# A change to a kernel

A Trainium2 kernel in raw Bass. Each change is traced through the code before it is run; then its result is given, and at the end why.

## The inputs

From the reference program:

~~~python
kernel_name = 'mk_adaln_d1_jaxref_r8_7c14a1'
~~~

The reference program's inputs, by name, type and shape:

~~~text
L0_attn_x: float32 [8, 512, 128]
L0_attn_A: float32 [64, 64]
L0_attn_Bw: float32 [64, 128]
L0_attn_Bb: float32 [64]
L0_attn_Cw: float32 [128, 64]
L0_attn_Cb: float32 [128]
L0_attn_Dw: float32 [128, 128]
L0_attn_Db: float32 [128]
L0_attn_W_ih: float32 [384, 128]
L0_attn_b_ih: float32 [384]
L0_attn_W_hh: float32 [384, 128]
L0_attn_b_hh: float32 [384]
L0_attn_proj_w: float32 [128, 128]
L0_attn_proj_b: float32 [128]
L0_attn_gate_w: float32 [2, 128]
L0_attn_gate_b: float32 [2]
L0_ffn_gate_w: float32 [8, 128]
L0_ffn_w1: float32 [8, 128, 512]
L0_ffn_b1: float32 [8, 512]
L0_ffn_w2: float32 [8, 512, 128]
L0_ffn_b2: float32 [8, 128]
L0_c: float32 [8, 128]
L0_wmod: float32 [128, 768]
~~~

## The kernel

This version passes the check below. Parts that the changes do not touch are left out, as marked.

~~~python
import concourse.bass as bass
from concourse import mybir
from contextlib import ExitStack
F32 = mybir.dt.float32
BF16 = mybir.dt.bfloat16
I32 = mybir.dt.int32
U32 = mybir.dt.uint32
ALU = mybir.AluOpType
ACT = mybir.ActivationFunctionType
AX = mybir.AxisListType
P = 128
B = 8
T = 16
NT = 32
SSM = 64
E = 8
FC = 4
EPS = 1e-5
BANK = 512
COLS = 64
S_WIDE = 64
KB = 3
W_HH, W_IH, W_B, W_DG = 0, 3 * P, 6 * P, 7 * P
W_PROJ = W_DG + P + 2
W_ROUTE = W_PROJ + P
W_MOD = W_ROUTE + E
W_ALL = W_MOD + 6 * P
BI_ALL = 2 * P + 2
CB_N, CB_IH, CB_HH = 0, 2, 5
CB_ALL = 8
C_ID, C_SCORE = 0, P
C_ALL = C_SCORE + E
Y_S, Y_G, Y_R = 0, P, P + 2
SEED_STEPS = 5
WG_R, WG_Z, WG_N, WG_M = 0, P, 2 * P, 3 * P
WG_PARTS = 4
BIAS_STEPS = 9
SIZE = [6, 7, 7, 7, 5]
NG = len(SIZE)
FIRST = [sum(SIZE[:k]) for k in range(NG)]
GMAX = max(SIZE)
SMAX = GMAX + E - 1
SLOT0 = [sum(SIZE[:k]) + k * (E - 1) for k in range(NG + 1)]
NSLOT = SLOT0[NG]
LAST = FIRST[-1]
NLAST = SIZE[-1] + E - 1
SIDE = 2 * P + 1
NO_TOKEN = 4194304.0
DISPATCH_STEPS = 10
PLACE_STEPS = 5
ROUTE_STEPS = 6
BLOCKS = -(-(E * GMAX + E - 1) // FC) * FC
NBUF = 7
RING = 12
NO = 4
W_EXP = 2 * FC * P + FC + P
ENDED = (2, 2, 0, 0, 0, 0, 0, 0, 0, 1, 1, 0, 0, 0, 1, 0)
NEXT = (0, 0, 0, 0, 0, 0, 0, 1, 1, 0, 0, 1, 1, 1, 0, 0)
ROOM = 2
PICK = ("ABCXD", "BDCAX")
DVE_COST = (270, 215)
DVE_ROOM = (0, 0, 0, 215, 0, 270, 270, 0, 215, 0, 0, 0, 0, 270, 270, 215)
DVE_EARLY = {2: 15, 4: 15, 9: 23, 10: 23}
ACT_ROOM = (1, 1, 1, 1, 2, 1, 2, 1, 1, 1, 2, 2, 1, 1, 2, 2)
def taken(u):
    return (ENDED[u % T] if u >= T else 0) + (NEXT[u % T] if u < (NT - 1) * T else 0)
def group_of_tile(j):
    return max(k for k in range(NG) if FIRST[k] <= j)
FIXED0 = SLOT0[NG - 1]
EXTRA0 = FIXED0 + E
def fixed_expert(n):
    return n - FIXED0 if FIXED0 <= n < EXTRA0 else None
def turn(n):
    return n if n < FIXED0 else n - E
def slot_of_turn(q):
    return q if q < FIXED0 else q + E
def group_of_slot(n):
    return max(k for k in range(NG) if SLOT0[k] <= n)
LEFT_END = (NT + 1) * T + T
def last_tile(k):
    return FIRST[k] + SIZE[k] - 1
def place_at(j, n):
    if j == NT - 1:
        return (j + 2) * T - 1
    if n < 2:
        return (j + 2) * T - 1
    return (j + 2) * T + (n - 2 if j + 2 < NT else 0)
def dispatch_at(k, n):
    at = (last_tile(k) + 2) * T
    return at + (2 + n if at < NT * T else 12 + n // 2)
def scatter_at(j):
    if j == NT - 1:
        return (j + 2) * T - 1
    return (j + 2) * T + (4 if j + 2 < NT else 0)
def rows_at(k):
    return dispatch_at(k, DISPATCH_STEPS - 1) + 1
def order_of_units(k):
    first, end = SLOT0[k], SLOT0[k + 1]
# ... lines 99 to 110 left out
def schedule():
    at, on_act, ready, act_ops, dve_used, relu_open = {}, set(), {}, {}, {}, set()
    def may(event, u, place):
        return event in ready and ready[event] <= (u, place)
    def ok(unit, u, place, first):
        kind, n, h = unit
        new = n == first
        if kind == "X":
            return new or may(("C", n - 1, 0), u, place)
        if kind == "A":
            return may(("X", n, 0), u, place) and (new or (may(("C", n - 1, h), u, place) and ("D", n - 1, h) in ready))
        if kind == "C":
            return may(("A", n, h), u, place) and ("A", n, 1) in ready and (new or ("B", n - 1, h) in ready)
        if kind == "D":
            return may(("A", n, h), u, place) and (new or may(("B", n - 1, 1), u, place))
        return may(("C", n, h), u, place) and ("D", n, 1) in ready
    def dve_room(u):
        return 270 if u // T < DVE_EARLY.get(u % T, 0) else DVE_ROOM[u % T]
    def home(unit, u, place):
        kind, n, h = unit
        if kind == "D" or unit[0::2] == ("B", 0):
            return "PE"
        if (kind == "B" or kind != "X" and h) and dve_used.get(u, 0) + DVE_COST[kind == "B"] <= dve_room(u):
            return "DVE"
        if kind != "B" and act_ops.get(u + (place > 0), 0) < ACT_ROOM[(u + (place > 0)) % T]:
            return "ACT"
        return None
    u = 0
    for k in range(NG - 1):
        first, end = SLOT0[k], SLOT0[k + 1]
# ... lines 141 to 169 left out
    def room(u):
        return 2 if u < (NT + 1) * T or u > LEFT_END else 3
# ... lines 172 to 187 left out
def pre_steps():
    pre, rstd = {}, {}
    for j in range(1, NT):
        at = (j - 1) * T
        steps = (at + 2, at + 3, at + 4, at + 5) if j < 3 else (at - 7, at - 6, at, at + 1)
        for part, u in enumerate(steps):
            pre.setdefault(u, []).append((j, part))
        rstd.setdefault(steps[1], []).append(j)
    return pre, rstd
PRE_AT, RSTD_AT = pre_steps()
UNITS, ON_ACT, RELU_OPEN = schedule()
Y_STEP = {n: u for u, what in UNITS.items() for kind, n, second in what if kind == "B" and second}
Y_AT = {u: n for n, u in Y_STEP.items()}
# ... lines 201 to 214 left out
GATHER_AT, FINAL_AT = final_steps()
OUT_AT = {j: u + (0 if u + 2 > NT * T else 2 if u % T == 2 else 1) for j, u in FINAL_AT.items()}
TAIL = NT * T + 1
TAIL_X = TAIL + 1
X_STEP = {n: u for u, what in UNITS.items() for kind, n, second in what if kind == "X"}
U_END = max(max(FINAL_AT.values()), max(UNITS)) + 5
def side_at(j):
    return (j + 2) * T + (10 if j < NT - 1 else 3)
SIDE_LOADS = side_at(NT - 1) + 7
def adaln_kernel(nc, x, silu_in, weights, ssm_weights, w1, b1, w2, b2, col_bias, bias_a, bias_b,
                 bias_const, const, out):
    ctx = ExitStack()
    with ctx:
        def sb(name, shape, dt=F32):
            return ctx.enter_context(nc.sbuf_tensor(name, shape, dt))
        def bank(name):
            return ctx.enter_context(nc.psum_tensor(name, [P, 512], F32))
        def sem(name):
            return ctx.enter_context(nc.semaphore(name))
# ... lines 234 to 260 left out
        zeros = sb("zeros", [P, BANK])
# ... lines 262 to 300 left out
        before = sb("before", [P, P], BF16)
        count_i = sb("count_i", [P, 16], I32)
        count = sb("count", [P, 16])
        block_i = sb("block_i", [P, E * GMAX], I32)
        block_row = sb("block_row", [P, E, GMAX])
# ... lines 306 to 310 left out
        over = sb("over", [P, E, GMAX])
        n_slots = sb("n_slots", [P, E])
        end_slot = sb("end_slot", [P, E])
        pos_f = sb("pos_f", [P, 1])
        pos = sb("pos", [P, NT], U32)
        passed = sb("passed", [P, SMAX, E])
        ended = sb("ended", [P, SMAX, E])
        expert_f = sb("expert_f", [P, SMAX])
        first_f = sb("first_f", [P, SMAX])
        block_f = sb("block_f", [P, SMAX])
        expert = sb("expert", [P, NG, SMAX], I32)
        place = sb("place", [P, NG, SMAX], I32)
        side = sb("side", [P, SIZE[-1], SIDE])
        side_fill = sb("side_fill", [P, SIDE])
        side_last = sb("side_last", [P, NLAST, SIDE])
        token_i = sb("token_i", [P, NT], I32)
        row_i = sb("row_i", [P, 1], I32)
        token = sb("token", [P, NLAST], U32)
        y_last = sb("y_last", [P, NLAST, P])
        fin_last = sb("fin_last", [P, NLAST, P])
        o_last = sb("o_last", [P, NLAST, P])
        xs_last = sb("xs_last", [P, NSLOT - FIXED0, P])
        xs_sb = sb("xs_sb", [P, NBUF, P])
        xT = sb("xT", [P, 2, P])
        hid_a = sb("hid_a", [P, 2, P])
        hid_b = sb("hid_b", [P, 2, P])
        y_sb = sb("y_sb", [P, NBUF, P])
        yg = sb("yg", [P, 4, P])
        fin_g = sb("fin_g", [P, P])
        o_sb = sb("o_sb", [P, NO, P])
        nz_bank = [bank("nz_bank0"), bank("nz_bank1")]
        rs_bank = [bank("rs_bank0"), bank("rs_bank1")]
        hid_bank = [bank("hid_bank_a"), bank("hid_bank_b")]
        y_bank = bank("y_bank")
        work = bank("work")
        side_rows = nc.dram_tensor("side_rows", (BLOCKS * P, SIDE), F32)
        rows = [nc.dram_tensor(f"rows{g}", (BLOCKS * P, P), F32) for g in range(3)]
        c_loaded, s_loaded, m_loaded = sem("c_loaded"), sem("s_loaded"), sem("m_loaded")
        x0_loaded, w_loaded, x_loaded = sem("x0_loaded"), sem("w_loaded"), sem("x_loaded")
        bias_loaded = sem("bias_loaded")
        bias_step, ones_set, ws_cleared = sem("bias_step"), sem("ones_set"), sem("ws_cleared")
        ct_done, ct_ready = sem("ct_done"), sem("ct_ready")
        mod_filled, mod_taken, mod_copied, mod_step, mod_ready = (
            sem("mod_filled"), sem("mod_taken"), sem("mod_copied"), sem("mod_step"), sem("mod_ready"))
        s_ready, bank_filled, w_all_loaded = sem("s_ready"), sem("bank_filled"), sem("w_all_loaded")
        state_zeroed, zeros_set, ring_cleared = sem("state_zeroed"), sem("zeros_set"), sem("ring_cleared")
        s_hist_ready, wg_scaled = sem("s_hist_ready"), sem("wg_scaled")
        uw_ready, gates_raw = sem("uw_ready"), sem("gates_raw")
        in_filled, iz_filled = sem("in_filled"), sem("iz_filled")
        r_ready, z_ready, rn_ready = sem("r_ready"), sem("z_ready"), sem("rn_ready")
        sig_ready = sem("sig_ready")
        r_seeded, n_seeded, z_seeded, s_seeded, seed_step = (
            sem("r_seeded"), sem("n_seeded"), sem("z_seeded"), sem("s_seeded"), sem("seed_step"))
        pre_n_ready, hs_ready, tanh_ready, h_ready = (
# ... lines 365 to 368 left out
        y_filled, gates_ready, yr_ready, mix_ready = (
            sem("y_filled"), sem("gates_ready"), sem("yr_ready"), sem("mix_ready"))
        mixg_done, x1_ready, ln2_step = sem("mixg_done"), sem("x1_ready"), sem("ln2_step")
        h2_ready, h2T_filled, h2T_ready = sem("h2_ready"), sem("h2T_filled"), sem("h2T_ready")
        logits_filled, lmax_done, ld_ready, sp_ready = (
            sem("logits_filled"), sem("lmax_done"), sem("ld_ready"), sem("sp_ready"))
        route_step, prob_done, onehot_ready = sem("route_step"), sem("prob_done"), sem("onehot_ready")
        iota_set, tables_set = sem("iota_set"), sem("tables_set")
        rank_filled, placed, dispatch = sem("rank_filled"), sem("placed"), sem("dispatch")
        rows_zeroed = [sem(f"rows_zeroed{g}") for g in range(3)]
        scattered, xs_loaded = [sem(f"scattered{g}") for g in range(3)], [sem(f"xs_loaded{b}") for b in range(NBUF)]
        wx_loaded = [sem(f"wx_loaded{b}") for b in range(NBUF)]
        y_stored = [sem(f"y_stored{b}") for b in range(NBUF)]
        yg_loaded = [sem(f"yg_loaded{b}") for b in range(4)]
        x_filled, xT_ready = sem("x_filled"), sem("xT_ready")
        side_set, side_filled, side_gate, side_scattered = (
            sem("side_set"), sem("side_filled"), sem("side_gate"), sem("side_scattered"))
        side_loaded = [sem(f"side_loaded{b}") for b in range(NLAST)]
        out_step, out_ready, out_scattered = sem("out_step"), sem("out_ready"), sem("out_scattered")
        last_loaded = [sem(f"last_loaded{b}") for b in range(NSLOT - FIXED0)]
        w1a_ready, w1b_ready, relu_a_ready, relu_b_ready = (
            sem("w1a_ready"), sem("w1b_ready"), sem("relu_a_ready"), sem("relu_b_ready"))
        w2_done, y_ready, fin_step, o_ready, stored = (
            sem("w2_done"), sem("y_ready"), sem("fin_step"), sem("o_ready"),
            [sem(f"stored{b}") for b in range(NO)])
        def ge(eng, s, n):
            if n > 0:
                eng.wait_ge(s, n)
        def exists(tile):
            return 0 <= tile < NT
        def steps(step):
            for u in range(U_END):
                step(u, u // T, u // T % 2, u % T)
        def work_step(c, t):
            return t if c < NT or t < 8 else t - 1 if t > 8 else None
        def below(n, b, m):
            return len(range(b, n, m)) if n > b else 0
        def r_cols(q, t, width=B):
            return rs_bank[q][:, t * B:t * B + width]
        def s_cols(g, width=B):
            return rs_bank[g // T % 2][0:SSM, P + g % T * B:P + g % T * B + width]
        def n_pairs(q, t, width=B):
            return nz_bank[q][:, 2 * t * B:2 * (t * B + width)].rearrange("p (b k) -> p b k", k=2)
        def z_cols(q, t, width=B):
            return nz_bank[1 - q][:, 2 * P + t * B:2 * P + t * B + width]
        def blocks(k):
            return rows[k % 3].ap().rearrange("(s p) d -> p s d", p=P)
        def side_blocks():
            return side_rows.ap().rearrange("(s p) d -> p s d", p=P)
        def x1_of(j):
            return x_sb[:, j * P:(j + 1) * P] if j < LAST else side[:, j - LAST, 0:P]
        def rows_bank(n):
            return hid_bank[0][:, P:2 * P] if X_STEP[n] < TAIL_X else rs_bank[0][:, 0:P]
        def bias1(n, chunk):
            if fixed_expert(n) is not None:
                return w_all[:, fixed_expert(n), 2 * FC * P + chunk:2 * FC * P + chunk + 1]
            return bx1[:, turn(n) % NBUF, chunk:chunk + 1]
# ... lines 426 to 430 left out
        def _(eng):
# ... lines 432 to 447 left out
            def zero_rows(g):
                eng.dma_start(rows[g].ap().rearrange("(p s r) d -> p s (r d)", p=P, r=FC),
                              zeros[:, :].unsqueeze(1).to_broadcast([P, BLOCKS // FC, BANK])
                              ).then_inc(rows_zeroed[g], 16)
            zero_rows(0)
            block_of = {}
            def load_expert(n):
# ... lines 455 to 466 left out
                if n >= EXTRA0:
                    eng.dma_start(xs_last[:, n - FIXED0:n - FIXED0 + 1, :],
                                  blocks(k)[:, bass.ds(at, 1), :]).then_inc(last_loaded[n - FIXED0], 16)
                    eng.dma_start(side_last[:, n - FIXED0:n - FIXED0 + 1, :],
                                  side_blocks()[:, bass.ds(at, 1), :]).then_inc(side_loaded[n - FIXED0], 16)
                    return
                eng.dma_start(xs_sb[:, b:b + 1, :], blocks(k)[:, bass.ds(at, 1), :]).then_inc(xs_loaded[b], 16)
            def load_fixed(n):
                k = NG - 1
                if n == FIXED0:
                    eng.wait_ge(scattered[k % 3], 16 * sum(SIZE[i] for i in range(k % 3, k + 1, 3)))
                at = fixed_expert(n) * GMAX
                eng.dma_start(xs_last[:, n - FIXED0:n - FIXED0 + 1, :],
                              blocks(k)[:, at:at + 1, :]).then_inc(last_loaded[n - FIXED0], 16)
            def load_side(n):
                if n == FIXED0:
                    eng.wait_ge(side_scattered, 16 * SIZE[-1])
                at = fixed_expert(n) * GMAX
                eng.dma_start(side_last[:, n - FIXED0:n - FIXED0 + 1, :],
                              side_blocks()[:, at:at + 1, :]).then_inc(side_loaded[n - FIXED0], 16)
            def store_y(n):
                k, b = group_of_slot(n), n % NBUF
                ge(eng, y_ready, n + 1)
                eng.dma_start(blocks(k)[:, bass.ds(block_of.pop(n), 1), :], y_sb[:, b:b + 1, :]).then_inc(y_stored[b], 16)
# ... lines 491 to 500 left out
            def step(u, c, q, t):
                if t == 0 and c == 10:
                    ge(eng, h_ready, u)
                    eng.wait_ge(side_set, 4)
                    eng.dma_start(side_blocks(), side_fill[:, :].unsqueeze(1).to_broadcast([P, BLOCKS, SIDE])
                                  ).then_inc(side_filled, 16)
                if t == 0 and c in (2, 6):
                    ge(eng, h_ready, u)
                    zero_rows(1 if c == 2 else 2)
                if Y_AT.get(u - 1, NSLOT) < FIXED0:
                    store_y(Y_AT[u - 1])
                if u == scatter_at(NT - 1) + 1:
                    for n in range(FIXED0, EXTRA0):
                        load_fixed(n)
                if u == SIDE_LOADS:
                    for n in range(FIXED0, EXTRA0):
                        load_side(n)
                for n in load_at.get(u, []):
                    load_expert(n)
                for j in range(LAST):
                    if u == OUT_AT[j] + 3 and OUT_AT[j] < TAIL:
                        ge(eng, o_ready, j + 1)
                        eng.dma_start(out[:, j * P:(j + 1) * P], o_sb[:, j % NO, :]).then_inc(stored[j % NO], 16)
            steps(step)
            for q in range(NO):
                eng.wait_ge(stored[q], 16 * below(LAST, q, NO))
            eng.wait_ge(out_scattered, 16 * NLAST)
        @block.gpsimd
        def _(eng):
            eng.memset(zeros[:, :], 0.0).then_inc(zeros_set, 1)
            eng.memset(ws_sb[:, :], 0.0).then_inc(ws_cleared, 1)
            eng.memset(half[:, :], -0.5).then_inc(zeros_set, 1)
            eng.memset(eps[:, :], EPS).then_inc(zeros_set, 1)
            eng.memset(r_fac[:, :, :, 0], 0.0).then_inc(state_zeroed, 1)
            eng.memset(s_ring[:, 1, T - 1, :], 0.0).then_inc(state_zeroed, 1)
            eng.memset(s_ring[:, 0, :, :], 0.0).then_inc(state_zeroed, 1)
            eng.memset(bias_bf[:, :], 0.0).then_inc(state_zeroed, 1)
            nc.gpsimd.iota(order_i[:, :], [[1, P]], base=0, channel_multiplier=-1).then_inc(iota_set, 1)
            nc.gpsimd.iota(count_i[:, :], [[1, 16]], base=0, channel_multiplier=0).then_inc(iota_set, 1)
            nc.gpsimd.iota(block_i[:, :], [[P, E * GMAX]], base=0, channel_multiplier=0).then_inc(iota_set, 1)
            nc.gpsimd.iota(token_i[:, :], [[1, NT]], base=0, channel_multiplier=NT).then_inc(side_set, 1)
            nc.gpsimd.iota(row_i[:, :], [[1, 1]], base=0, channel_multiplier=1).then_inc(side_set, 1)
            eng.wait_ge(zeros_set, 3)
            def rstd(j, mv, ve, rs, step, ve_done, ready):
                ge(eng, step, 3 * j + 2)
                ge(eng, ready, j)
                nc.gpsimd.tensor_tensor(ve[:, :], mv[:, 1:2], eps[:, :], ALU.add).then_inc(ve_done, 1)
                ge(eng, ve_done, j + 1)
                nc.gpsimd.tensor_tensor(rs[:, :], ve[:, :], half[:, :], ALU.pow).then_inc(ready, 1)
            def index(tensor, j):
                return bass.IndirectOffsetOnAxis(ap=tensor[:, j:j + 1], axis=0)
            def scatter(j):
                k = group_of_tile(j)
                if j == FIRST[k]:
                    eng.wait_ge(rows_zeroed[k % 3], 16)
                    if k >= 3:
                        for b in range(4):
                            ge(eng, yg_loaded[b], 16 * below(FIRST[k - 2], b, 4))
                eng.wait_ge(placed, PLACE_STEPS * (j + 1))
                nc.gpsimd.indirect_dma_start(rows[k % 3].ap(), index(pos, j),
                                             h2_ring[:, j % RING, :], None).then_inc(scattered[k % 3], 16)
            def scatter_side(j):
                eng.wait_ge(side_filled, 16)
                eng.wait_ge(side_gate, j - LAST + 1)
                ge(eng, ln2_step, 3 * j + 3)
                nc.gpsimd.indirect_dma_start(side_rows.ap(), index(pos, j),
                                             side[:, j - LAST, :], None).then_inc(side_scattered, 16)
            def scatter_out(n):
                m = n - FIXED0
                eng.wait_ge(out_ready, m + 1)
                nc.gpsimd.indirect_dma_start(out.rearrange("p (j d) -> (p j) d", d=P), index(token, m), o_last[:, m, :], None,
                                             bounds_check=P * NT - 1, oob_is_err=False).then_inc(out_scattered, 16)
            def gather(j):
                k = group_of_tile(j)
                for b in range(NBUF):
                    ge(eng, y_stored[b], 16 * below(SLOT0[k + 1], b, NBUF))
                ge(eng, o_ready, j - 3)
                nc.gpsimd.indirect_dma_start(yg[:, j % 4, :], None,
                                             rows[k % 3].ap(), index(pos, j)).then_inc(yg_loaded[j % 4], 16)
            rstd(0, mv1, ve1, rs1, ln1_step, ve1_done, rs1_ready)
            eng.wait_ge(w_loaded, 48)
            for at, src, columns, by in ((WG_R, W_HH, 2 * P, 0.5), (WG_N, W_HH + 2 * P, P, 0.25), (WG_M, W_HH, P, -0.25)):
                nc.gpsimd.tensor_scalar(wg[:, at:at + columns], w_sb[:, src:src + columns], by, None,
                                        ALU.mult).then_inc(wg_scaled, 1)
            nc.gpsimd.tensor_scalar(w_sb[:, W_PROJ:W_PROJ + P], w_sb[:, W_PROJ:W_PROJ + P], 0.5, None,
                                    ALU.mult).then_inc(wg_scaled, 1)
            def step(u, c, q, t):
                for tile in RSTD_AT.get(u, []):
                    rstd(tile, mv1, ve1, rs1, ln1_step, ve1_done, rs1_ready)
                if t == 7 and exists(c - 1):
                    rstd(c - 1, mv2, ve2, rs2, ln2_step, ve2_done, rs2_ready)
                for j in range(NT):
                    if u == scatter_at(j):
                        ge(eng, h_ready, min(u, NT * T))
                        scatter(j)
                    if j >= LAST and u == side_at(j) + 2:
                        ge(eng, h_ready, min(u, NT * T))
                        scatter_side(j)
                    if j < LAST and u == GATHER_AT[j]:
                        ge(eng, h_ready, min(u, NT * T))
                        gather(j)
# ... lines 602 to 605 left out
        def _(eng):
            eng.dma_start(w_sb[:, W_MOD:], weights[:, W_MOD:]).then_inc(m_loaded, 16)
            eng.wait_ge(zeros_set, 1)
            def clear(ring, first, end, width):
                nc.scalar.copy(ring[:, 1, first:end, :], zeros[:, 0:width].unsqueeze(1).to_broadcast(
                    [P, end - first, width])).then_inc(ring_cleared, 1)
            eng.wait_ge(c_loaded, 16)
            nc.scalar.activation(ct_sig[:, :], ct_sb[:, :], ACT.Silu).then_inc(ct_done, 1)
            clear(s_ring, 0, 8, S_WIDE)
            def pre_transposed(j, q):
                ge(eng, h1T_filled, j + 1)
                nc.scalar.copy(h1T[:, q, :], work[:, 0:P]).then_inc(h1T_ready, 1)
            def seed_r(q):
                nc.scalar.copy(r_cols(q, 0, P), r_seed[:, :]).then_inc(r_seeded, 1)
            def seed_s(q):
                nc.scalar.copy(rs_bank[q][:, P:2 * P], s_seed[:, :]).then_inc(s_seeded, 1)
            def seed_nh(q):
                nc.scalar.copy(n_pairs(q, 0, P)[:, :, 0], n_seed[:, :]).then_inc(n_seeded, 1)
            def copy_ni(j, q):
                ge(eng, in_filled, j + 1)
                nc.scalar.activation(n_pairs(q, 0, P)[:, :, 1], work[:, 0:P], ACT.Identity,
                                     bias=n_bias[:, 0:1]).then_inc(n_seeded, 1)
            def copy_z(j, q):
                ge(eng, iz_filled, j + 1)
                nc.scalar.activation(z_cols(q, 0, P), (work if j else y_bank)[:, 0:P], ACT.Identity,
                                     bias=gate_bias[:, 1:2]).then_inc(z_seeded, 1)
            def exponentials(j):
                ge(eng, ld_ready, j + 1)
                ge(eng, prob_done, j)
                nc.scalar.activation(sp[:, :], ld[:, :], ACT.Tanh, scale=0.5).then_inc(sp_ready, 1)
            def leaves_by_act(kind, i, second):
                return kind in "XAC" and (not second or (kind, i, second) in ON_ACT)
# ... lines 638 to 714 left out
            def store_out(j):
                ge(eng, o_ready, j + 1)
                eng.dma_start(out[:, j * P:(j + 1) * P], o_sb[:, j % NO, :]).then_inc(stored[j % NO], 16)
# ... lines 718 to 731 left out
        def _(eng):
# ... lines 733 to 735 left out
            nc.vector.tensor_copy(ct_tok[:, :].rearrange("p (t b) -> p t b", b=B),
                                  ct_sig[:, :].unsqueeze(1).to_broadcast([P, T, B])).then_inc(ct_ready, 1)
            def layer_norm(j, st, mv, rs, xc, scale, shift, out, step, rs_ready, ready, part):
                xs = x_sb[:, j * P:(j + 1) * P] if st is st1 else x1_of(j)
# ... lines 740 to 744 left out
                if part == 2:
                    ge(eng, step, 3 * j + 2)
                    nc.vector.scalar_tensor_tensor(out=xc[:, :], in0=xs, scalar=mv[:, 0:1], in1=scale,
                                                   op0=ALU.subtract, op1=ALU.mult).then_inc(step, 1)
                if part == 3:
                    ge(eng, step, 3 * j + 3)
                    ge(eng, rs_ready, j + 1)
                    nc.vector.scalar_tensor_tensor(out=out, in0=xc[:, :], scalar=rs[:, 0:1], in1=shift,
                                                   op0=ALU.mult, op1=ALU.add).then_inc(ready, 1)
            def pre(j, part):
                if part == 3:
                    ge(eng, h1T_filled, j)
                layer_norm(j, st1, mv1, rs1, xc1, mod_ca, mod_sa, h1[:, :], ln1_step, rs1_ready, h1_ready, part)
            def post(j, part):
                if part == 3 and j >= RING:
                    k = group_of_tile(j - RING)
                    ge(eng, scattered[k % 3], 16 * sum(SIZE[i] for i in range(k % 3, k + 1, 3)))
                layer_norm(j, st2, mv2, rs2, xc2, mod_cb, mod_sb, h2_ring[:, j % RING, :], ln2_step, rs2_ready, h2_ready,
                           part)
# ... lines 764 to 770 left out
            eng.wait_ge(seed_step, 1)
            nc.vector.tensor_scalar(r_seed[:, :], zeros[:, 0:P], gate_bias[:, 0:1], None, ALU.add).then_inc(seed_step, 1)
            nc.vector.tensor_scalar(s_seed[:, :], zeros[:, 0:P], gate_bias[:, 2:3], None, ALU.add).then_inc(seed_step, 1)
            nc.vector.tensor_scalar(n_seed[:, :], zeros[:, 0:P], cb_sb[:, CB_N:CB_N + 1], 0.5,
                                    ALU.add, ALU.mult).then_inc(seed_step, 1)
            nc.vector.scalar_tensor_tensor(out=n_bias[:, :], in0=cb_sb[:, CB_N:CB_N + 1], scalar=0.5,
                                           in1=cb_sb[:, CB_N + 1:CB_N + 2], op0=ALU.mult,
                                           op1=ALU.add).then_inc(seed_step, 1)
            eng.wait_ge(seed_step, SEED_STEPS)
            eng.wait_ge(mod_filled, 1)
            nc.vector.tensor_scalar(mod_ca, nz_bank[0][:, P:2 * P], 1.0, None, ALU.add).then_inc(mod_taken, 1)
            nc.vector.tensor_copy(mod_sa, nz_bank[0][:, 0:P]).then_inc(mod_taken, 1)
            eng.wait_ge(mod_taken, 1)
# ... lines 784 to 794 left out
            def modulation(n):
                if n == 0:
                    eng.wait_ge(mod_copied, 1)
                    nc.vector.tensor_scalar(mod_cb, mod_cb, 1.0, None, ALU.add).then_inc(mod_step, 1)
                if n == 1:
                    nc.vector.tensor_scalar(ms, gates, 0.0, 2.0, ALU.is_ge, ALU.mult).then_inc(mod_step, 1)
                if n == 2:
                    nc.vector.scalar_tensor_tensor(out=ma, in0=gates, scalar=-1.0, in1=gates,
                                                   op0=ALU.mult, op1=ALU.max).then_inc(mod_step, 1)
                if n == 3:
                    eng.wait_ge(mod_step, 3)
                    nc.vector.tensor_scalar(ma, ma, 0.25, None, ALU.max).then_inc(mod_step, 1)
                if n == 4:
                    eng.wait_ge(mod_step, 4)
                    nc.vector.scalar_tensor_tensor(out=gates, in0=ms, scalar=-1.0, in1=ma,
                                                   op0=ALU.add, op1=ALU.mult).then_inc(mod_ready, 1)
            def bias_part(n):
                if n == 0:
# ... lines 813 to 820 left out
                if what == 1 and k == 0:
                    nc.vector.tensor_scalar(bias_bf[0:KB, :], part_b[:, :], mask, None, ALU.mult).then_inc(bias_step, 1)
                if what == 1 and k > 0:
                    nc.vector.scalar_tensor_tensor(out=bias_bf[0:KB, :], in0=part_b[:, :], scalar=mask,
                                                   in1=bias_bf[0:KB, :], op0=ALU.mult, op1=ALU.add).then_inc(bias_step, 1)
                if what == 2:
                    nc.vector.tensor_tensor(part_f[:, :], part_f[:, :], part_b[:, :],
                                            ALU.subtract).then_inc(bias_step, 1)
            def route(j, jq, t):
# ... lines 830 to 832 left out
                if t == 11:
# ... lines 834 to 837 left out
                    nc.vector.scalar_tensor_tensor(out=score[:, :], in0=ld[:, :], scalar=0.0,
                                                   in1=const_sb[:, C_SCORE:C_SCORE + E],
                                                   op0=ALU.is_ge, op1=ALU.mult).then_inc(route_step, 1)
                if t == 12:
                    ge(eng, route_step, ROUTE_STEPS * j + 1)
# ... lines 843 to 846 left out
                if t == 13:
                    ge(eng, sp_ready, j + 1)
                    nc.vector.tensor_scalar(sn[:, :], sp[:, :], -1.0, 1.0, ALU.mult, ALU.add).then_inc(route_step, 1)
                    ge(eng, route_step, ROUTE_STEPS * j + 3)
                    nc.vector.reciprocal(rn[:, :], sn[:, :]).then_inc(route_step, 1)
                if t == 14:
                    ge(eng, route_step, ROUTE_STEPS * j + 4)
                    nc.vector.scalar_tensor_tensor(out=ex[:, :], in0=sp[:, :], scalar=1.0, in1=rn[:, :],
                                                   op0=ALU.add, op1=ALU.mult).then_inc(route_step, 1)
                    ge(eng, route_step, ROUTE_STEPS * j + 5)
                    nc.vector.reduce_sum(esum[:, :], ex[:, :], AX.X).then_inc(route_step, 1)
# ... lines 858 to 860 left out
            def tables(n):
                if n == 0:
                    eng.wait_ge(iota_set, 3)
                    nc.vector.tensor_scalar(before[:, :], order_i[:, :], 0.0, None, ALU.is_gt).then_inc(tables_set, 1)
                if n == 1:
                    nc.vector.tensor_copy(count[:, :], count_i[:, :]).then_inc(tables_set, 1)
                    nc.vector.tensor_copy(block_row[:, :, :].rearrange("p e i -> p (e i)"),
                                          block_i[:, :]).then_inc(tables_set, 1)
                if n == 2:
                    eng.wait_ge(tables_set, 4)
            def place_rows(j, n):
                done = PLACE_STEPS * j
                before_j = block_row[:, :, 0] if j in FIRST else next_row[:, j - 1, :]
                if n == 0:
                    ge(eng, rank_filled, j + 1)
                    ge(eng, placed, done)
                    nc.vector.tensor_tensor(row[:, :], before_j, work[:, 0:E], ALU.add).then_inc(placed, 1)
                if n == 1:
                    nc.vector.tensor_tensor(next_row[:, j, :], before_j, work[:, P:P + E], ALU.add).then_inc(placed, 1)
                if n == 2:
                    ge(eng, placed, done + 2)
                    nc.vector.tensor_tensor(row_own[:, :], row[:, :], onehot[:, j, :], ALU.mult).then_inc(placed, 1)
                if n == 3:
                    ge(eng, placed, done + 3)
                    nc.vector.reduce_sum(pos_f[:, :], row_own[:, :], AX.X).then_inc(placed, 1)
                if n == 4:
                    ge(eng, placed, done + 4)
                    nc.vector.tensor_copy(pos[:, j:j + 1], pos_f[:, :]).then_inc(placed, 1)
            def lay_out(k, n):
                fixed = 1 if k == NG - 1 else 0
                m, s = SIZE[k], SIZE[k] - 1 if fixed else SIZE[k] + E - 1
                ge(eng, placed, PLACE_STEPS * (last_tile(k) + 1))
                ge(eng, dispatch, DISPATCH_STEPS * k + n)
                if n == 0:
                    nc.vector.tensor_tensor(over[:, :, 0:m],
                                            next_row[:, last_tile(k), :].unsqueeze(2).to_broadcast([P, E, m]),
                                            block_row[:, :, 0:m], ALU.is_gt).then_inc(dispatch, 1)
                if n == 1:
                    nc.vector.reduce_sum(n_slots[:, :], over[:, :, fixed:m], AX.X).then_inc(dispatch, 1)
                if n == 2:
                    nc.vector.tensor_tensor_scan(end_slot[:, :], ones_e[:, :], n_slots[:, :], 0.0,
                                                 ALU.mult, ALU.add).then_inc(dispatch, 1)
                ends = end_slot[:, :].unsqueeze(1).to_broadcast([P, s, E])
                if n == 3:
                    nc.vector.tensor_tensor(passed[:, 0:s, :], ends, count[:, 0:s].unsqueeze(2).to_broadcast([P, s, E]),
                                            ALU.is_le).then_inc(dispatch, 1)
                if n == 4:
                    nc.vector.reduce_sum(expert_f[:, 0:s], passed[:, 0:s, :], AX.X).then_inc(dispatch, 1)
                if n == 5:
                    nc.vector.tensor_tensor(ended[:, 0:s, :], passed[:, 0:s, :], ends, ALU.mult).then_inc(dispatch, 1)
                if n == 6:
                    nc.vector.reduce_max(first_f[:, 0:s], ended[:, 0:s, :], AX.X).then_inc(dispatch, 1)
                if n == 7:
                    nc.vector.scalar_tensor_tensor(out=block_f[:, 0:s], in0=expert_f[:, 0:s], scalar=float(GMAX),
                                                   in1=first_f[:, 0:s], op0=ALU.mult,
                                                   op1=ALU.subtract).then_inc(dispatch, 1)
                if n == 8:
                    nc.vector.tensor_tensor(place[:, k, 0:s], block_f[:, 0:s], count[:, fixed:fixed + s],
                                            ALU.add).then_inc(dispatch, 1)
                if n == 9:
                    nc.vector.tensor_scalar(expert[:, k, 0:s], expert_f[:, 0:s], float(E - 1), None,
                                            ALU.min).then_inc(dispatch, 1)
            def step(g, c, q, t):
# ... lines 924 to 929 left out
                if exists(c):
                    ge(eng, rn_ready, 2 * g + 2)
                    pairs = nz_bank[q][:, 2 * t * B:2 * (t + 1) * B]
                    nc.vector.tensor_tensor_scan(pairs, r_fac[:, k, :, :].rearrange("p b k -> p (b k)"), pairs,
                                                 0.0, ALU.mult, ALU.add).then_inc(pre_n_ready, 1)
                if exists(c):
                    ge(eng, sig_ready, g + 1)
                    nc.vector.scalar_tensor_tensor(out=mw[:, k, :], in0=v_fac[:, k, :], scalar=1.0,
                                                   in1=h_ring[:, pq, pt, :], op0=ALU.subtract,
                                                   op1=ALU.mult).then_inc(uw_ready, 1)
                    ge(eng, tanh_ready, g + 1)
                    nc.vector.scalar_tensor_tensor(out=u[:, k, :], in0=v_fac[:, k, :], scalar=1.0,
                                                   in1=n_fac[:, k, :], op0=ALU.add, op1=ALU.mult).then_inc(uw_ready, 1)
                    ge(eng, uw_ready, 2 * g + 2)
                    nc.vector.scalar_tensor_tensor(out=h_ring[:, q, t, :], in0=mw[:, k, :], scalar=-0.5,
                                                   in1=u[:, k, :], op0=ALU.mult, op1=ALU.add).then_inc(h_ready, 1)
                j, w = c - 1, work_step(c, t)
                if exists(j):
# ... lines 948 to 952 left out
                    if t == 3:
                        ge(eng, yr_ready, j + 1)
                        nc.vector.scalar_tensor_tensor(out=mix[:, :], in0=work[:, Y_S:Y_S + P],
                                                       scalar=g_sb[:, 0:1], in1=yr_sb[:, :],
                                                       op0=ALU.mult, op1=ALU.add).then_inc(mix_ready, 1)
                    if t == 4:
                        ge(eng, mix_ready, j + 1)
                        nc.vector.tensor_tensor(mixg[:, :], mix[:, :], mod_ga, ALU.mult).then_inc(mixg_done, 1)
                    if t == 5:
                        ge(eng, mixg_done, j + 1)
# ... lines 963 to 965 left out
                        post(j, 0)
                    if t == 7:
                        post(j, 1)
                        post(j, 2)
                    if w == 8:
                        post(j, 3)
                    if w and 10 <= w <= (15 if c < NT else 12):
                        route(j, 1 - q, w)
                if c == NT + 1 and t < 2:
                    route(NT - 1, q, 13 + t)
                if c == 0 and t < BIAS_STEPS:
                    bias_part(t)
                if c == 0 and BIAS_STEPS <= t < BIAS_STEPS + 5:
                    modulation(t - BIAS_STEPS)
                if c == 1 and t < 3:
                    tables(t)
                if c == 2 and t == 0:
                    eng.wait_ge(side_set, 2)
                    nc.vector.tensor_scalar(side_fill[:, :], zeros[:, 0:SIDE], row_i[:, 0:1], NO_TOKEN,
                                            ALU.add, ALU.add).then_inc(side_set, 1)
                if c == 2 and t == 1:
                    nc.vector.tensor_copy(side[:, :, 2 * P], token_i[:, LAST:NT]).then_inc(side_set, 1)
                for i in range(NT):
                    for n in range(PLACE_STEPS):
                        if g == place_at(i, n):
                            place_rows(i, n)
                for i in range(NG):
                    for n in range(DISPATCH_STEPS):
                        if g == dispatch_at(i, n):
                            lay_out(i, n)
                for tile, part in PRE_AT.get(g, []):
                    pre(tile, part)
                for kind, n, second in UNITS.get(g, []):
                    if second and kind in "AC" and (kind, n, second) not in ON_ACT:
                        h = kind == "C"
                        ge(eng, w1b_ready, 2 * n + h + 1)
                        nc.vector.tensor_scalar(hid_b[:, h, :], hid_bank[1][:, 0:P], bias1(n, 2 * h + 1), 0.0,
                                                ALU.add, ALU.max).then_inc(relu_b_ready, 1)
                    if second and kind == "B":
                        ge(eng, w2_done, 2 * n + 2)
                        if n < FIXED0:
                            ge(eng, y_stored[n % NBUF], 16 * (n // NBUF))
                        b2_n = (bx2[:, turn(n) % NBUF, :] if fixed_expert(n) is None
                                else w_all[:, fixed_expert(n), 2 * FC * P + FC:W_EXP])
                        nc.vector.tensor_tensor(y_sb[:, n % NBUF, :] if n < FIXED0 else y_last[:, n - FIXED0, :],
                                                y_bank[:, 0:P], b2_n, ALU.add).then_inc(y_ready, 1)
                if Y_AT.get(g - 1, 0) >= FIXED0:
                    n = Y_AT[g - 1]
                    m = n - FIXED0
                    eng.wait_ge(side_loaded[m], 16)
                    ge(eng, y_ready, n + 1)
                    nc.vector.tensor_tensor(fin_last[:, m, :], y_last[:, m, :], side_last[:, m, P:2 * P],
                                            ALU.mult).then_inc(out_step, 1)
                    nc.vector.tensor_copy(token[:, m:m + 1], side_last[:, m, 2 * P:SIDE]).then_inc(out_step, 1)
                    ge(eng, out_step, 2 * m + 2)
                    nc.vector.tensor_tensor(o_last[:, m, :], fin_last[:, m, :], side_last[:, m, 0:P],
                                            ALU.add).then_inc(out_ready, 1)
                for j in range(LAST):
                    if g == FINAL_AT[j]:
                        eng.wait_ge(yg_loaded[j % 4], 16 * (j // 4 + 1))
                        ge(eng, o_ready, j)
                        nc.vector.scalar_tensor_tensor(out=fin_g[:, :], in0=yg[:, j % 4, :], scalar=prob[:, j:j + 1],
                                                       in1=mod_gb, op0=ALU.mult, op1=ALU.mult).then_inc(fin_step, 1)
                    if g == OUT_AT[j]:
                        ge(eng, fin_step, j + 1)
                        ge(eng, stored[j % NO], 16 * (j // NO))
                        nc.vector.tensor_tensor(o_sb[:, j % NO, :], fin_g[:, :], x_sb[:, j * P:(j + 1) * P],
                                                ALU.add).then_inc(o_ready, 1)
            steps(step)
        @block.tensor
        def _(eng):
            def mm(out, weights, moving, start, stop, skip_group_check=False):
                for c in range(0, weights.shape[1], COLS):
                    last = nc.tensor.matmul(out[c:c + COLS], weights[:, c:c + COLS], moving, start=start, stop=stop,
                                            skip_group_check=skip_group_check)
                return last
            def transpose(out, tile):
                return mm(out, tile, ident, start=True, stop=True)
            def fill(filled):
                mm(filled, zeros[:, 0:P], zeros[:, 0:filled.shape[1]], start=True, stop=True).then_inc(bank_filled, 1)
            eng.wait_ge(zeros_set, 1)
            fill(nz_bank[0][:, 0:3 * P])
# ... lines 1048 to 1052 left out
            for k in range(2):
                mm(nz_bank[k][:, 0:3 * P], ct_tok[:, :], w_sb[:, W_MOD + k * 3 * P:W_MOD + (k + 1) * 3 * P],
                   start=False, stop=True, skip_group_check=True).then_inc(mod_filled, 1)
            def pre(j, q, part):
                if part == 0:
# ... lines 1058 to 1082 left out
            def state_space(g, pq, pt):
                return mm(s_cols(g, S_WIDE), ws_sb[:, 0:SSM], s_ring[:, pq, pt, :],
                          start=False, stop=True, skip_group_check=True)
            def carried(g):
                q, t = g // T % 2, g % T
                if g == 1:
                    eng.wait_ge(wg_scaled, WG_PARTS)
                ge(eng, uw_ready, 2 * g - 1)
                mm(r_cols(q, t), wg[:, WG_M:WG_M + P], mw[:, (g - 1) % 2, :], start=False, stop=True, skip_group_check=True)
            def count_of(kinds, u, place):
                return sum(kind in kinds and second
                           for at, what in UNITS.items() if at <= u
                           for i, (kind, n, second) in enumerate(what) if at < u or i < place)
            def hold_clock(u, place, width):
                ge(eng, relu_b_ready, count_of("AC", u, place))
                mm(hid_bank[1][:, 0:width], ident, w_sb[:, W_MOD:W_MOD + width], start=True, stop=True)
# ... lines 1099 to 1131 left out
            def repeated(columns):
                return columns.unsqueeze(1).to_broadcast([P, P // E, E])
            def tile_work(c, q, t, g):
                j = c - 1
                if exists(j):
# ... lines 1137 to 1143 left out
                    if t == 1:
# ... lines 1145 to 1148 left out
                        mm(work[:, Y_S:Y_S + P], s_hist[:, :], ws_sb[:, P:2 * P],
                           start=False, stop=True).then_inc(y_filled, 1)
                    if t == 9:
                        ge(eng, h2_ready, j + 1)
# ... lines 1153 to 1159 left out
                    if t == (13 if j == NT - 1 else 14):
# ... lines 1161 to 1167 left out
                        mm(work[:, P:2 * P], ones_bf[:, :], repeated(onehot[:, j, :]),
                           start=False, stop=True, skip_group_check=True).then_inc(rank_filled, 1)
                if exists(c + 1):
                    if t == 7:
# ... lines 1172 to 1182 left out
            def step(g, c, q, t):
# ... lines 1184 to 1188 left out
                if exists(c):
                    k = (t - 1) % 2
                    ge(eng, uw_ready, 2 * g)
                    mm(r_cols(q, t), wg[:, WG_R:WG_R + P] if g else w_sb[:, W_HH:W_HH + P], u[:, k, :],
                       start=False, stop=True, skip_group_check=True).then_inc(r_ready, 1)
                    ge(eng, h_ready, g)
                    if g == 0:
# ... lines 1196 to 1198 left out
                    mm(n_pairs(q, t), wg[:, WG_N:WG_N + P] if g else w_sb[:, W_HH + 2 * P:W_HH + 3 * P],
                       h_ring[:, pq, pt, :].unsqueeze(2).to_broadcast([P, B, 2]),
                       start=False, stop=True, skip_group_check=True).then_inc(rn_ready, 1)
                    if g == 0:
                        ge(eng, z_seeded, 1)
# ... lines 1204 to 1207 left out
                    mm(z_cols(q, t), wg[:, WG_Z:WG_Z + P] if g else w_sb[:, W_HH + P:W_HH + 2 * P], h_ring[:, pq, pt, :],
                       start=False, stop=True, skip_group_check=True).then_inc(z_ready, 1)
                w = work_step(c, t)
                if w != 9:
# ... lines 1212 to 1233 left out
def kernel(**inputs):
# ... lines 1235 to 1238 left out
    f32 = np.float32
    def zeros(*shape):
        return np.zeros(shape, f32)
    x = a["attn_x"].reshape(B, NT, T, P).transpose(2, 0, 1, 3).reshape(P, NT * P)
# ... lines 1243 to 1254 left out
    def rows(*parts):
        return np.tile(np.concatenate(parts), (KB, 1))
# ... lines 1257 to 1262 left out
    arrays = dict(x=x, silu_in=a["c"].T, weights=weights, ssm_weights=ssm_weights, w1=w1, b1=b1, w2=w2, b2=np.tile(a["ffn_b2"].reshape(-1), (P, 1)),
# ... lines 1264 to 1266 left out
    for name, array in arrays.items():
        array = np.ascontiguousarray(array)
        feeds[f"in_{name}"] = array
        args.append(nc.dram_tensor(f"in_{name}", array.shape, mybir.dt.from_np(array.dtype),
                                   kind="ExternalInput").ap())
    args.append(nc.dram_tensor("out_0", (P, NT * P), F32, kind="ExternalOutput").ap())
# ... lines 1273 to 1277 left out
~~~

## The check

Each version is built for the chip and then run in the instruction-level simulator with its race detector on. The run must end, and the outputs must be finite and agree with the reference within bounds. A version can fail by a data race, a semaphore race, a deadlock, NaN or inf, wrong values, a read of memory that it has not written, or a refusal by the build. The simulator fills memory that was never written with NaN and refuses most reads of bytes that still belong to an earlier tile.

## Change 1, to the kernel above

~~~diff
--- before.py
+++ after.py
@@ -45,7 +45,7 @@
 LAST = FIRST[-1]
 NLAST = SIZE[-1] + E - 1
 SIDE = 2 * P + 1
-NO_TOKEN = 4194304.0
+NO_TOKEN = float(P * NT)
 DISPATCH_STEPS = 10
 PLACE_STEPS = 5
 ROUTE_STEPS = 6
@@ -343,6 +343,7 @@
         hid_bank = [bank("hid_bank_a"), bank("hid_bank_b")]
         y_bank = bank("y_bank")
         work = bank("work")
+        out_rows = nc.dram_tensor("out_rows", (P * NT + P, P), F32)
         side_rows = nc.dram_tensor("side_rows", (BLOCKS * P, SIDE), F32)
         rows = [nc.dram_tensor(f"rows{g}", (BLOCKS * P, P), F32) for g in range(3)]
         c_loaded, s_loaded, m_loaded = sem("c_loaded"), sem("s_loaded"), sem("m_loaded")
@@ -384,7 +385,8 @@
         side_set, side_filled, side_gate, side_scattered = (
             sem("side_set"), sem("side_filled"), sem("side_gate"), sem("side_scattered"))
         side_loaded = [sem(f"side_loaded{b}") for b in range(NLAST)]
-        out_step, out_ready, out_scattered = sem("out_step"), sem("out_ready"), sem("out_scattered")
+        out_step, out_ready, out_scattered, last_stored = (
+            sem("out_step"), sem("out_ready"), sem("out_scattered"), sem("last_stored"))
         last_loaded = [sem(f"last_loaded{b}") for b in range(NSLOT - FIXED0)]
         w1a_ready, w1b_ready, relu_a_ready, relu_b_ready = (
             sem("w1a_ready"), sem("w1b_ready"), sem("relu_a_ready"), sem("relu_b_ready"))
@@ -522,9 +524,12 @@
                         ge(eng, o_ready, j + 1)
                         eng.dma_start(out[:, j * P:(j + 1) * P], o_sb[:, j % NO, :]).then_inc(stored[j % NO], 16)
             steps(step)
+            eng.wait_ge(out_scattered, 16 * NLAST)
+            eng.dma_start(out[:, LAST * P:], out_rows.ap()[0:P * NT, :].rearrange("(p j) d -> p (j d)", j=NT)[:, LAST * P:]
+                          ).then_inc(last_stored, 16)
             for q in range(NO):
                 eng.wait_ge(stored[q], 16 * below(LAST, q, NO))
-            eng.wait_ge(out_scattered, 16 * NLAST)
+            eng.wait_ge(last_stored, 16)
         @block.gpsimd
         def _(eng):
             eng.memset(zeros[:, :], 0.0).then_inc(zeros_set, 1)
@@ -568,8 +573,8 @@
             def scatter_out(n):
                 m = n - FIXED0
                 eng.wait_ge(out_ready, m + 1)
-                nc.gpsimd.indirect_dma_start(out.rearrange("p (j d) -> (p j) d", d=P), index(token, m), o_last[:, m, :], None,
-                                             bounds_check=P * NT - 1, oob_is_err=False).then_inc(out_scattered, 16)
+                nc.gpsimd.indirect_dma_start(out_rows.ap(), index(token, m), o_last[:, m, :],
+                                             None).then_inc(out_scattered, 16)
             def gather(j):
                 k = group_of_tile(j)
                 for b in range(NBUF):
@@ -981,8 +986,8 @@
                     tables(t)
                 if c == 2 and t == 0:
                     eng.wait_ge(side_set, 2)
-                    nc.vector.tensor_scalar(side_fill[:, :], zeros[:, 0:SIDE], row_i[:, 0:1], NO_TOKEN,
-                                            ALU.add, ALU.add).then_inc(side_set, 1)
+                    nc.vector.tensor_scalar(side_fill[:, :], row_i[:, 0:1].to_broadcast([P, SIDE]), NO_TOKEN, None,
+                                            ALU.add).then_inc(side_set, 1)
                 if c == 2 and t == 1:
                     nc.vector.tensor_copy(side[:, :, 2 * P], token_i[:, LAST:NT]).then_inc(side_set, 1)
                 for i in range(NT):
~~~

### Trace

1. Hunks, in the diff's order.
 - `NO_TOKEN` falls from 4194304.0 to 128 * 32 = 4096.0.
 - A DRAM tensor `out_rows` of (4096 + 128, 128) fp32, or 4224 rows, is added.
 - A semaphore `last_stored` is added.
 - At the end of the sync queue, the wait `out_scattered >= 16 * NLAST` moves before the `stored` waits. A DRAM-to-DRAM copy from `out_rows` into `out[:, LAST * P:]` follows it, and a wait on `last_stored` replaces the old last wait.
 - `scatter_out` writes `out_rows` instead of a view of `out`. `bounds_check` and `oob_is_err=False` go.
 - `side_fill` comes from `row_i` broadcast to [128, 257] plus 4096, with no `zeros` operand and no second op.

2. Constants. `SIZE` sums to 6+7+7+7+5 = 32. `LAST` = 27, `NLAST` = 5+7 = 12, `GMAX` = 7, and `BLOCKS` rounds 56+7 = 63 up to 64. The last group has 5 * 128 = 640 tokens, and its 12 slots carry 12 * 128 = 1536 rows.

3. Is the new `side_fill` instruction legal and ordered? `row_i[:, 0:1]` is an int32 SBUF column with step 0 over 257 elements. The output is fp32 and the scalar is an immediate. VectorE converts integer operands to fp32, exactly below 2^24, and 4096 + 127 = 4223 is far below that. `eng.wait_ge(side_set, 2)` follows the iotas of `token_i` and `row_i`, which each add 1. The vector op makes 3 and the copy into `side[:, :, 2 * P]` makes 4, which is what sync awaits before filling `side_rows`. The producer and the counts are unchanged, so this suspicion closes.

4. Which indices reach `scatter_out`? `token_i` holds 32 * p + j. Columns 27..31 go into `side[..., 256]` and are scattered into `side_rows`. Every other row of `side_rows` keeps its fill. The fill DMA writes `side_fill[p, :]` to row s * 128 + p of each block, so an unclaimed row at position p carries token 4096 + p. `token` is a U32 copy of column 256. Real indices are at most 127 * 32 + 31 = 4095, and filler indices run 4096..4223. All lie below 4224, so removing the bounds check causes no access beyond `out_rows`.

5. Is every byte that the final copy reads written? The view `(p j) d -> p (j d)` sliced from column 27 * 128 selects rows 32 * p + 27 through 32 * p + 31. These are the 640 tokens of tiles 27..31. The passing kernel delivered exactly those rows to `out`, and the routing, placement and loads are untouched. The dump rows 4096..4223 are outside `[0:P * NT, :]`. Source and destination are both 128 x 640, with contiguous runs of 640 floats. No unwritten read arises here.

6. Does the copy wait for all scatters? `out_scattered` gains 16 per scatter, and 12 scatters give 192. The sync wait is 16 * 12 = 192, the full total, so it cannot be met by partial increments of a subset. The copy adds 16 to `last_stored`, and sync waits for 16. The scatters depend on `out_ready`, which does not depend on this final sync code. The earlier `out` stores cover columns below 27 * 128, disjoint from the copy. No deadlock or overlap on `out` appears.

7. Are fill values harmful? Filler rows of `o_last` are `y_last * side + side` with side values near 4100, smaller than the old 4.2 million. They land only in dump rows. The values are finite wherever `y_last` is, as before.

8. Are the index lists unique within one scatter? One `scatter_out` handles 128 partitions. A filler at partition p has index 4096 + p, so fillers differ between partitions, and real tokens appear once. The Trainium skill's DMA page requires unique destinations within one indirect scatter, and that holds.

9. Are destinations unique between scatters? Of 1536 scattered rows, 640 are real, so 896 are fillers that fall on 128 dump rows. 896 / 128 = 7, so by pigeonhole some row 4096 + p is written by at least seven scatters, whatever the routing. With m = 0 and m = 1, whenever both blocks have a filler at position p, both write `out_rows[4096 + p, :]`, 512 bytes. Previously both indices exceeded `bounds_check=P * NT - 1` and were dropped.

10. What orders those writes? `scatter_out` has one wait: `eng.wait_ge(out_ready, m + 1)`. For m = 0 it needs 1, for m = 5 it needs 6, for m = 11 it needs 12. `out_ready` comes from the VectorE add that made `o_last[:, m, :]`. That add waits for `side_loaded[m]`, `y_ready` and `out_step`, never for an earlier scatter. `out_scattered` is awaited only by sync at the end. Some gpsimd step lines are left out, but the printed helper contains no completion wait. The Trainium skill's DMA page states that two DMAs through the same engine or queue are not ordered in their writes, and that only a completion semaphore orders them. The shared gpsimd queue therefore does not separate these writes.

11. Could the final data hide it? Nothing reads rows 4096..4223, so values would agree with the reference. The check has a race detector, however, and overlapping unordered DRAM writes are a conflict regardless of use. The passing kernel keeps its concurrent scatter destinations distinct: `pos` differs per token, and surplus slots get distinct blocks through the unclamped `expert_f`. It therefore gives no example of two unordered writes to one row. Whether the detector resolves indirect rows, or treats one queue as ordered, is not fixed by the printed lines.

12. Weighing. Bounds, initialisation, wait counts and the broadcast close. The repeated dump rows do not: the 896 fillers force repeats on every input, and no wait lies between the scatters. The forecast is a data race on `out_rows` between successive `scatter_out` DMAs. The remaining doubt is how the detector sees indirect writes from one queue; if it accepts them, the outputs should be right.

Verdict before the run: it fails with a data race (chance of passing: 40 in 100).

### Result

The version failed with a data race.

~~~text
RaceCondition: Single-core race (core 0)
WRITE(out_rows) without proper synchronization with prior op WRITE(out_rows) that updates out_scattered to 16, but this WRITE only waited on out_scattered >= 0. Both are SDMA packets (numbered per (queue, engine) ring, over the whole run, in the order their producers registered them): prior is packet #58 on SWDGE queue 0 (qPoolDynamic) engine 8; current is packet #60 on SWDGE queue 0 (qPoolDynamic) engine 8: same ring (engine 8), but no packet from #58 up to (not including) #60 carries DMB or WB, and a bit on the later packet itself orders nothing before it. Remedy: DMB or WB on the earlier pa [cut]
Prior Instruction I-2954 :  PL DMACopy out=[dt.float32@out_rows_set:[[128, 4224], [1, 128]]] in=[dt.float32@o_last_set:[[1536, 128], [1, 128]], dt.uint32@token_set:[[12, 128], [1, 1]], R[Pool_last_index_2952]] queue=qPoolDynamic mode=Copy oob_is_err=True cce_op=AluOpType.bypass single_packet=False ant_dge_precooked=False  update:S[out_scattered]+=16
Current Instruction I-2970 :  PL DMACopy out=[dt.float32@out_rows_set:[[128, 4224], [1, 128]]] in=[dt.float32@o_last_set+128:[[1536, 128], [1, 128]], dt.uint32@token_set+1:[[12, 128], [1, 1]], R[Pool_last_index_2968]] queue=qPoolDynamic mode=Copy oob_is_err=True cce_op=AluOpType.bypass single_packet=False ant_dge_precooked=False  update:S[out_scattered]+=16
~~~

## Trying a fix

Steps 9 and 10 found it: I-2954 is `scatter_out` for m = 0, I-2970 for m = 1, offset 128 in `o_last`. The latter waited on `out_scattered >= 0`, needing 16. Repair: await all earlier scatters, since filler tokens repeat by position. The message's remedy is cut.

~~~diff
--- before.py
+++ after.py
@@ -574,4 +574,5 @@
                 m = n - FIXED0
                 eng.wait_ge(out_ready, m + 1)
+                ge(eng, out_scattered, 16 * m)
                 nc.gpsimd.indirect_dma_start(out_rows.ap(), index(token, m), o_last[:, m, :],
                                              None).then_inc(out_scattered, 16)
~~~

Each scatter now starts only after the full 16 * m of its predecessors, so any two writes of one dump row are ordered. The increments come from earlier scatters on the same queue, which wait for nothing later, so no cycle arises if the left-out calls go in ascending m, as the `out_ready` counts suggest. Sync still sees 192. The hidden risk is the final copy from `out_rows`, which the first race kept from being reached; its ranges and wait appear sound. Chance of passing: 88 in 100.

The patched version passed the check.

The run confirms that the wait ends the reported race and that no second fault follows in the check; it was not run on a chip. The patch cures the fault, giving up all overlap between the twelve `scatter_out` DMAs. Giving each slot its own 128 rows of `out_rows`, with its own filler tokens, should have kept it. The ascending order of m, a guess at left-out calls, did not deadlock in the run.

## Why change 1 failed

Indirect writes that may hit one DRAM row need a completion wait or an explicit GpSimd drain between them: sharing a queue, even a ring, does not order the writes. The message and the Trainium skill's DMA page agree. Before the change, `bounds_check=P * NT - 1` dropped every filler, so these scatters had no row in common.

On a chip only the dump rows would be in doubt, and the final copy reads `[0:P * NT, :]`, so the code shows only the checker objects.

The trace in hindsight. The forecast was right; steps 9 and 10 decided it, and both hold.

Step 10 rested partly on left-out gpsimd lines; the message's "only waited on out_scattered >= 0" settles that no hidden wait stood between the two reported scatters. Step 11 left open whether the detector treats one queue as ordered; without a DMB or WB it does not order one write after another. With that, the first kernel shows that the detector resolves indirect rows: its `scatter_out` DMAs into `out` have no completion wait between them in the printed helper either, and it passes.

To carry over. When a bounds check that dropped filler indices is replaced by spare rows, count the fillers across all the scatters: unless each has its own row or a completion wait or an explicit GpSimd drain lies between the scatters, their writes to a shared dump row are unordered, even on one queue.
